# A change to a kernel

A Trainium2 kernel in raw Bass. Each change is traced through the code before it is run; then its result is given, and at the end why.

## The inputs

From the reference program:

~~~python
kernel_name = 'mk_lm_tower_d1_tok_ids256_r4_e57e85'
~~~

The reference program's inputs, by name, type and shape:

~~~text
x: int32 [32, 128]
fside_BS_continuous_positions: float32 [32, 128]
L0_tok_emb: float32 [64, 64]
L0_tok_locality_shapes: float32 [64, 4]
L0_tok_w1: float32 [128, 64, 7]
L0_tok_b1: float32 [128]
L0_tok_w2: float32 [64, 128, 5]
L0_tok_b2: float32 [64]
L0_tok_w3: float32 [1, 64, 3]
L0_tok_b3: float32 [1]
L0_tok_multiscale_widths: float32 [4]
L0_tok_scale_weights: float32 [4]
L0_attn_Wq: float32 [64, 512]
L0_attn_bq: float32 [512]
L0_attn_Wk: float32 [64, 512]
L0_attn_bk: float32 [512]
L0_attn_Wv: float32 [64, 512]
L0_attn_bv: float32 [512]
L0_attn_Wo: float32 [512, 64]
L0_attn_bo: float32 [64]
L0_ffn_Wq_pk: float32 [64, 512]
L0_ffn_pk_keys: float32 [2, 64, 8, 32]
L0_ffn_Wq: float32 [64, 512]
L0_ffn_keys_table: float32 [32768, 64]
L0_ffn_values_table: float32 [32768, 64]
L0_ffn_Wo: float32 [512, 64]
~~~

## The kernel

This version passes the check below. Parts that the changes do not touch are left out, as marked.

~~~python
import math
from contextlib import ExitStack
import numpy as np
import concourse.bass as bass
from concourse import mybir
F32 = mybir.dt.float32
I32 = mybir.dt.int32
U32 = mybir.dt.uint32
ALU = mybir.AluOpType
ACT = mybir.ActivationFunctionType
AX_X = mybir.AxisListType.X
B, S, D = 32, 128, 64
# ... lines 13 to 15 left out
NSC = 4
H = 8
LAT = 512
NK, DK = 64, 32
TOP = 16
# ... lines 21 to 26 stand in the diff
PHI_INT = 1618.0
TTT_SCALE = PHI_INT / 8.0
SIN_C = PHI * math.sqrt(2.0) * 51.85
COS_C = math.pi / PHI
ROUND = 12582912.0
TWO_PI = 6.283185
# ... lines 33 to 37 left out
LAST_RUNS = PAIRS_OF.index(1)
CONSTS = {}
_at = 0
for _name, _width in (("ident", 128), ("causal", S), ("candno", NCAND), ("headof", H), ("vocab", 1),
                      ("bytepos", 1), ("lneps", 1), ("halfpi", 1)):
# ... lines 43 to 49 stand in the diff
    p = np.arange(128)
    def put(name, value):
        a, b = CONSTS[name]
        c[:, a:b] = value
    put("ident", np.eye(128, dtype=np.float32))
# ... lines 55 to 63 left out
def build(nc, d):
    ctx = ExitStack()
    with ctx:
        def sb(name, shape, dt=F32):
            return ctx.enter_context(nc.sbuf_tensor(name, shape, dt))
        def sem(name):
            return ctx.enter_context(nc.semaphore(name))
# ... lines 71 to 78 left out
        neg_b3 = sb("neg_b3", [128, 1])
# ... lines 80 to 83 left out
        wq = sb("wq", [D + 1, LAT])
        wk = sb("wk", [D + 1, LAT])
        wv = sb("wv", [D + 1, LAT])
        wo = sb("wo", [128, 4, D])
        bo = sb("bo", [1, D])
        f_wq = sb("f_wq", [D, LAT])
        f_wpk = sb("f_wpk", [D, LAT])
        pkbd = sb("pkbd", [128, 4, 4 * NK])
        f_wo = sb("f_wo", [128, 4, D])
        ones = sb("ones", [1, 128])
        def const(name, parts=128):
            a, b = CONSTS[name]
            return cst[0:parts, a:b]
        ident = const("ident")
# ... lines 98 to 101 left out
        conv2 = sb("conv2", [C2, S + K3 - 1])
        looked = sb("looked", [128, D + 4])
        col = sb("col", [128, 24])
        (CENTER, ABSW, PHASE, ECTX, EAMP, CTX, AMP, SUM, MEAN, VAR, SD, RS, NEWT) = [
            col[:, i:i + 1] for i in range(13)]
# ... lines 107 to 120 left out
        h2 = sb("h2", [128, D])
        xc = sb("xc", [128, D])
        sq = sb("sq", [128, D])
        xn = sb("xn", [128, 128])
        xt = sb("xt", [D + 1, S])
        xt2 = sb("xt2", [D, S])
        qt = sb("qt", [128, 4, S])
        kt = sb("kt", [128, 4, S])
        vt = sb("vt", [128, LAT])
        big_a = sb("big_a", [128, H, S])
        big_b = sb("big_b", [128, H, S])
        big_c = sb("big_c", [128, H, S])
        big_d = sb("big_d", [128, H, S])
        big_i = sb("big_i", [128, H, S], I32)
        hstat = sb("hstat", [128, 4, H])
        attn_t = sb("attn_t", [128, H, S])
        ctx_t = sb("ctx_t", [128, 4, S])
# ... lines 138 to 146 left out
        picks = sb("picks", [128, H, TOP, NCAND])
        row_no = sb("row_no", [128, H, TOP])
        weight = sb("weight", [128, H, TOP])
        rows_t = sb("rows_t", [128, S], U32)
# ... lines 151 to 162 stand in the diff
        ps_s = ctx.enter_context(nc.psum_tensor("scores", [128, H, S], F32))
        ps_t = ctx.enter_context(nc.psum_tensor("turned", [128, H, S], F32))
        ps_kv = ctx.enter_context(nc.psum_tensor("kvsum", [128, S, H], F32))
        ps_conv1 = ps_a[:, 0:S]
        ps_conv2 = ps_a[0:C2, S:2 * S]
        ps_conv3 = ps_a[:, 2 * S:2 * S + 1]
        ps_look = ps_b[:, 0:D + 4]
# ... lines 170 to 214 stand in the diff
        dve_step, act_step, pool_step = sem("dve_step"), sem("act_step"), sem("pool_step")
        class Steps:
            def __init__(self, eng, own):
                self.eng, self.own, self.n = eng, own, 0
            def finish(self):
                self.settle()
                self.eng.sem_clear(self.own)
                self.n = 0
            def step(self, ins):
                ins.then_inc(self.own, 1)
                self.n += 1
            def settle(self):
                self.eng.wait_ge(self.own, self.n)
            def link(self, ins):
                self.step(ins)
                self.settle()
        weight_loads = [
# ... lines 232 to 241 left out
            (wo[:, :, :], d["wo"].rearrange("(c p) n -> p c n", p=128)), (bo[:, :], d["bo"][:, :]),
            (f_wq[:, :], d["f_wq"][:, :]), (f_wpk[:, :], d["f_wpk"][:, :]),
            (f_wo[:, :, :], d["f_wo"].rearrange("(c p) n -> p c n", p=128)),
        ]
        key_loads = [(pkbd[DK * (h % 4):DK * (h % 4 + 1), 2 * p + h // 4, NK * (h % 4):NK * (h % 4 + 1)],
# ... lines 247 to 313 stand in the diff
                act.wait_ge(turn_set, b + 1)
# ... lines 315 to 366 stand in the diff
            step, settle, link = own.step, own.settle, own.link
            V = nc.vector
            def over_keys(x):
                return x.unsqueeze(2).to_broadcast([128, H, S])
            def normalise(src, n, b):
                link(V.tensor_reduce(SUM, src, AX_X, ALU.add))
                link(V.tensor_scalar(MEAN, SUM, 1.0 / D, None, ALU.mult))
                link(V.tensor_scalar(xc[:, :], src, MEAN, None, ALU.subtract))
# ... lines 375 to 386 stand in the diff
                settle()
                for u in groups:
                    step(V.max_index(numbers[:, u, 0:8], out[:, u, 0:8], values[:, u, :]))
                    step(V.match_replace(spare[:, u, :], out[:, u, 0:8], values[:, u, :], LOWEST))
                settle()
                for u in groups:
                    step(V.max(out[:, u, 8:16], spare[:, u, :]))
                settle()
# ... lines 395 to 404 stand in the diff
                step(V.tensor_scalar(CENTER, looked[:, D:D + 1], 0.05, const("bytepos"), ALU.mult, ALU.add))
                link(V.scalar_tensor_tensor(ABSW, looked[:, D + 1:D + 2], -1.0, looked[:, D + 1:D + 2],
                                            ALU.mult, ALU.max))
                step(V.tensor_scalar(width[:, :], scale_width[:, :], ABSW, 1e-5, ALU.mult, ALU.add))
                step(V.tensor_scalar(PHASE, looked[:, D + 3:D + 4], 0.5, 0.25, ALU.mult, ALU.add))
                settle()
                step(V.reciprocal(rwidth[:, :], width[:, :]))
                dve.wait_ge(pos_in, 16 * (b + 1))
# ... lines 413 to 417 left out
                V.tensor_scalar(z[:, :, :], turn[:, :, :], -16.0, None, ALU.max).then_inc(z_set, 1)
                dve.wait_ge(z_set, b + 1)
                link(V.tensor_scalar(turn[:, :, :], z[:, :, :], PHASE, None, ALU.add))
                link(V.tensor_scalar(whole[:, :, :], turn[:, :, :], ROUND, -ROUND, ALU.add, ALU.add))
                V.tensor_tensor(turn[:, :, :], turn[:, :, :], whole[:, :, :], ALU.subtract).then_inc(turn_set, 1)
                dve.wait_ge(gate_exp, b + 1)
# ... lines 424 to 427 left out
                dve.wait_ge(gauss_done, b + 1)
                dve.wait_ge(wave_done, b + 1)
                link(V.tensor_tensor(wave[:, :, :], wave[:, :, :], gauss[:, :, :], ALU.mult))
                link(V.tensor_scalar(basis[:, :], wave[:, 0, :], coef[:, 0:1], None, ALU.mult))
                for s in range(1, NSC):
                    ins = V.scalar_tensor_tensor(basis[:, :], wave[:, s, :], coef[:, s:s + 1], basis[:, :],
                                                 ALU.mult, ALU.add)
                    if s < NSC - 1:
                        link(ins)
                ins.then_inc(amps_set, 1)
                dve.wait_ge(field_done, b + 1)
                link(V.tensor_copy(h1[:, :], ps_field))
# ... lines 440 to 445 stand in the diff
                link(V.tensor_copy(big_i[:, :, :], big_a[:, :, :]))
                link(V.tensor_tensor(big_b[:, :, :], big_i[:, :, :], big_a[:, :, :], ALU.is_gt))
                link(V.tensor_tensor(big_c[:, :, :], big_i[:, :, :], big_b[:, :, :], ALU.subtract))
                link(V.tensor_scalar(big_i[:, :, :], big_c[:, :, :], 1.0 / 3.0, 0.25, ALU.mult, ALU.add))
# ... lines 450 to 457 stand in the diff
                dve.wait_ge(exp_done, b + 1)
                link(V.tensor_reduce(hstat[:, 1, :], big_a[:, :, :], AX_X, ALU.add))
                link(V.reciprocal(hstat[:, 2, :], hstat[:, 1, :]))
                V.tensor_tensor(big_a[:, :, :], big_a[:, :, :], over_keys(hstat[:, 2, :]),
# ... lines 462 to 486 stand in the diff
                for src, dst in ((top, cand), (top_nof, cand_row)):
                    at = 0
                    for a in range(LAST_RUNS):
                        n = PAIRS_OF[a]
                        step(V.tensor_tensor(dst[:, :, at:at + n], src[:, H:2 * H, 0:n],
                                             src[:, 0:H, a:a + 1].to_broadcast([128, H, n]), ALU.add))
                        at += n
                    n = TOP - LAST_RUNS
                    step(V.tensor_tensor(dst[:, :, at:at + n], src[:, 0:H, LAST_RUNS:TOP],
                                         src[:, H:2 * H, 0:1].to_broadcast([128, H, n]), ALU.add))
                settle()
# ... lines 498 to 503 stand in the diff
                                     .to_broadcast([128, H * TOP, NCAND]),
                                     const("candno").unsqueeze(1).to_broadcast([128, H * TOP, NCAND]),
                                     ALU.is_equal))
                link(V.tensor_tensor(picks[:, :, :, :], picks[:, :, :, :],
                                     cand_row[:, :, :].unsqueeze(2).to_broadcast([128, H, TOP, NCAND]), ALU.mult))
                step(V.tensor_reduce(row_no[:, :, :].rearrange("p h r -> p (h r)"), flat, AX_X, ALU.add))
                dve.wait_ge(best_exp, b + 1)
                link(V.tensor_reduce(hstat[:, 0, :], weight[:, :, :], AX_X, ALU.add))
                link(V.reciprocal(hstat[:, 1, :], hstat[:, 0, :]))
                V.tensor_tensor(weight[:, :, :], weight[:, :, :],
                                hstat[:, 1, :].unsqueeze(2).to_broadcast([128, H, TOP]),
                                ALU.mult).then_inc(picks_set, 1)
                dve.wait_ge(picks_turned, b + 1)
                if not (isinstance(b, int) and b == 0):
# ... lines 518 to 577 stand in the diff
                ins.then_inc(conv1_sum, 1)
                mm(ps_look, onehot[:, K1 // 2:K1 // 2 + S], vocab_rows[:, :], start=True,
                   stop=True).then_inc(lookup_done, 1)
                pe.wait_ge(conv1_act, b + 1)
                for k in range(K2):
                    ins = mm(ps_conv2, w2[:, k, :], conv1[:, k:k + S], start=(k == 0), stop=(k == K2 - 1))
                ins.then_inc(conv2_sum, 1)
                pe.wait_ge(conv2_act, b + 1)
# ... lines 586 to 677 stand in the diff
    a = {k: np.asarray(v) for k, v in inputs.items()}
    consts, row_base = shape_constants()
    layout = {
        "ids": a["x"].reshape(-1),
# ... lines 682 to 712 left out
~~~

## The check

Each version is built for the chip and then run in the instruction-level simulator with its race detector on. The run must end, and the outputs must be finite and agree with the reference within bounds. A version can fail by a data race, a semaphore race, a deadlock, NaN or inf, wrong values, a read of memory that it has not written, or a refusal by the build. The simulator fills memory that was never written with NaN and refuses most reads of bytes that still belong to an earlier tile. The race detector takes semaphore waits and drains, with what follows from them, as order. Queue order serves between TensorE's matmuls and transposes, except in the row-tile case below; on another engine it does not order a compute instruction's write after an earlier compute instruction's read, whatever the distance. It also counts as data races, when nothing orders them, two engines on one PSUM bank and 32-partition quadrant, reads included; two matmuls from different row tiles of one tiling mode into one bank and quadrant; and two Pool instructions in which different Q7 cores both read or both write the same 16 partitions, the cores being counted from each operand's start partition. A wait on an engine's compute instruction covers its earlier compute instructions. Most reads of SBUF or PSUM bytes last written under another tensor's name are refused, padding included.

## Change 1, to the kernel above

~~~diff
--- before.py
+++ after.py
@@ -21,6 +21,7 @@
 ROWS = NK * NK
 GT = 16
 NG = S // GT
+LATE = (6, 7)
 KVW = 2 * D
 PHI = (1.0 + math.sqrt(5.0)) / 2.0
 PHI_INV = float(np.float32(1.0 / PHI))
@@ -43,7 +44,7 @@
     CONSTS[_name] = (_at, _at + _width)
     _at += _width
 NCONST = _at
-def slot(h):
+def score_slot(h):
     return 4 * (h % 2) + h // 2
 def shape_constants():
     c = np.zeros((128, NCONST), np.float32)
@@ -151,12 +152,19 @@
         weight_t = sb("weight_t", [128, S])
         rows_live = sb("rows_live", [128, S], U32)
         wmask = sb("wmask", [128, S, H])
-        xt2_live = sb("xt2_live", [D, S])
-        h2_live = sb("h2_live", [128, D])
+        xt2_1 = sb("xt2_1", [D, S])
+        h2_1 = sb("h2_1", [128, D])
+        xt2_2 = sb("xt2_2", [D, S])
+        h2_2 = sb("h2_2", [128, D])
         gat = sb("gat", [128, S, KVW])
         kvt = sb("kvt", [128, H, S])
         f_qt = sb("f_qt", [D, H, S])
         f_v = sb("f_v", [128, H, D])
+        f_a = sb("f_a", [128, H, S])
+        f_b = sb("f_b", [128, H, S])
+        f_stat = sb("f_stat", [128, 4, H])
+        f_t = sb("f_t", [128, H, S])
+        f_ctx = sb("f_ctx", [128, 4, S])
         out_sb = sb("out_sb", [128, D])
         ps = [ctx.enter_context(nc.psum_tensor(f"bank{i}", [128, 512], F32)) for i in range(2)]
         ps_a, ps_b = ps
@@ -170,45 +178,47 @@
         ps_field = ps_b[:, 128:128 + D]
         ps_xt = ps_b[:, 256:256 + S]
         ps_out = ps_b[:, 384:384 + D]
-        ps_no = ps_b[:, 0:128]
-        ps_w = ps_b[:, 128:256]
+        ps_no = ps_t[:, 0, :]
+        ps_w = ps_t[:, 1, :]
         ps_q = ps_s[:, 0:4, :]
         ps_k = ps_s[:, 4:8, :]
         ps_v = ps_t[:, 0:4, :].rearrange("p a b -> p (a b)")
         ps_ctx = ps_a[:, :].rearrange("p (c q) -> p c q", c=4)
         loaded = sem("loaded")
         ready = sem("ready")
-        ids_in, pos_in, stored = sem("ids_in"), sem("pos_in"), sem("stored")
+        ids_in, pos_in = sem("ids_in"), sem("pos_in")
+        stored = sem("stored")
         onehot_set, conv1_sum, lookup_done, conv1_act = (
             sem("onehot_set"), sem("conv1_sum"), sem("lookup_done"), sem("conv1_act"))
         conv2_sum, conv2_act, conv3_sum, gate_exp = (
             sem("conv2_sum"), sem("conv2_act"), sem("conv3_sum"), sem("gate_exp"))
-        looked_up = sem("looked_up")
-        z_set, turn_set, gauss_done, wave_done = sem("z_set"), sem("turn_set"), sem("gauss_done"), sem("wave_done")
+        looked_up, z_set, turn_set, gauss_done, wave_done = (
+            sem("looked_up"), sem("z_set"), sem("turn_set"), sem("gauss_done"), sem("wave_done"))
         amps_set, field_done = sem("amps_set"), sem("field_done")
+        var_set, sd_done = sem("var_set"), sem("sd_done")
         xn_set, xt_done, xt_copied = sem("xn_set"), sem("xt_done"), sem("xt_copied")
-        var_set, sd_done = sem("var_set"), sem("sd_done")
         qkv_done, q_copied, k_copied, v_copied = (
             sem("qkv_done"), sem("q_copied"), sem("k_copied"), sem("v_copied"))
-        scores_done, abs_done, shifted, exp_done = (
-            sem("scores_done"), sem("abs_done"), sem("shifted"), sem("exp_done"))
-        prob_set, damp_turn, damp_exp, damp_cos, damp_sin = (
-            sem("prob_set"), sem("damp_turn"), sem("damp_exp"), sem("damp_cos"), sem("damp_sin"))
-        damped, turned_done, turned_copied = sem("damped"), sem("turned_done"), sem("turned_copied")
+        scores_done, abs_done, scores_used, shifted, exp_done = (
+            sem("scores_done"), sem("abs_done"), sem("scores_used"), sem("shifted"), sem("exp_done"))
+        prob_set, damp_turn, damp_exp, damp_cos, damp_sin, damped = (
+            sem("prob_set"), sem("damp_turn"), sem("damp_exp"), sem("damp_cos"), sem("damp_sin"), sem("damped"))
+        turned_done, turned_copied = sem("turned_done"), sem("turned_copied")
         ctx_done, ctx_copied, out_done = sem("ctx_done"), sem("ctx_copied"), sem("out_done")
         pkq_done, pkq_copied, sim_done = sem("pkq_done"), sem("pkq_copied"), sem("sim_done")
         best_shifted, best_exp, picks_set, picks_turned = (
             sem("best_shifted"), sem("best_exp"), sem("picks_set"), sem("picks_turned"))
         rows_ready = sem("rows_ready")
         rows_taken = sem("rows_taken")
-        handed = sem("handed")
         landed = [sem(f"landed{g}") for g in range(NG)]
+        wmask_set = sem("wmask_set")
         group_used = [sem(f"group_used{g}") for g in range(NG)]
+        kept = sem("kept")
         kv_copied = sem("kv_copied")
         fq_done, fq_copied, fv_done, fv_copied = (
             sem("fq_done"), sem("fq_copied"), sem("fv_done"), sem("fv_copied"))
-        fsim_done, fshifted, fexp_done, fprob_set = (
-            sem("fsim_done"), sem("fshifted"), sem("fexp_done"), sem("fprob_set"))
+        fsim_done, fsim_used, fshifted, fexp_done, fprob_set = (
+            sem("fsim_done"), sem("fsim_used"), sem("fshifted"), sem("fexp_done"), sem("fprob_set"))
         fturned_done, fturned_copied, fctx_done, fctx_copied, fout_done, out_set = (
             sem("fturned_done"), sem("fturned_copied"), sem("fctx_done"), sem("fctx_copied"),
             sem("fout_done"), sem("out_set"))
@@ -247,67 +257,77 @@
                       d["pk"][p, h]) for p in range(2) for h in range(H)]
         N_LOADS = 16 * (len(weight_loads) + len(key_loads))
         block = ctx.enter_context(nc.Block())
+        def stages(b):
+            return {"search": b < B, "field": b < B - 1, "combine": 1 <= b <= B, "rear": 2 <= b <= B + 1}
+        FULL = {"search": True, "field": True, "combine": True, "rear": True}
+        LOOP = (2, B - 1)
+        def run_slots(eng, slot):
+            for b in range(LOOP[0]):
+                slot(b, **stages(b))
+            with eng.Fori(*LOOP) as b:
+                slot(b, **FULL)
+            for b in range(LOOP[1], B + 2):
+                slot(b, **stages(b))
         @block.sync
         def _(sp):
             def load(b):
                 sp.dma_start(ids[:, :], d["ids"][bass.ds(b * S, S)].partition_broadcast(VOCAB)).then_inc(ids_in, 16)
                 sp.dma_start(pos[:, :], d["pos"][bass.ds(b * S, S)].partition_broadcast(128)).then_inc(pos_in, 16)
-            def load_next(b):
-                sp.wait_ge(onehot_set, b)
-                sp.wait_ge(z_set, b)
-                load(b)
-            def store(b):
-                sp.wait_ge(out_set, b + 1)
-                sp.dma_start(d["out"][bass.ds(b * S, S), :], out_sb[:, :]).then_inc(stored, 16)
+            def slot(b, search, field, combine, rear):
+                if field:
+                    sp.wait_ge(onehot_set, b + 1)
+                    sp.wait_ge(z_set, b + 1)
+                    load(b + 1)
+                if rear:
+                    sp.wait_ge(out_set, b - 1)
+                    sp.dma_start(d["out"][bass.ds((b - 2) * S, S), :], out_sb[:, :]).then_inc(stored, 16)
             load(0)
             for dst, src in weight_loads:
                 sp.dma_start(dst, src).then_inc(loaded, 16)
             sp.wait_ge(ready, 1)
             for dst, src in key_loads:
                 sp.dma_start(dst, src).then_inc(loaded, 16)
-            with sp.Fori(1, B) as b:
-                load_next(b)
-                store(b - 1)
-            store(B - 1)
-            sp.wait_ge(stored, 16 * B)
+            run_slots(sp, slot)
+            sp.wait_ge(stored, 16 * (B + 1))
         @block.gpsimd
         def _(pool):
             own = Steps(pool, pool_step)
-            def gather(b):
+            def gather(b, first=False):
                 pool.wait_ge(rows_ready, b + 1)
-                if not (isinstance(b, int) and b == 0):
+                if not first:
                     for g in range(NG):
                         pool.wait_ge(landed[g], 16 * GT * b)
-                own.step(pool.tensor_tensor(rows_live[:, :], rows_t[:, :],
+                own.link(pool.tensor_tensor(rows_live[:, :], rows_t[:, :],
                                             row_base[:, :].to_broadcast([128, S]), ALU.add))
-                own.settle()
                 pool.sem_inc(rows_taken, 1)
                 for g in range(NG):
                     own.settle()
-                    if not (isinstance(b, int) and b == 0):
+                    if not first:
                         pool.wait_ge(group_used[g], b)
                     for t in range(g * GT, (g + 1) * GT):
                         pool.indirect_dma_start(
                             gat[:, t, :], None, d["table"][:, :],
                             bass.IndirectOffsetOnAxis(rows_live[:, t:t + 1], 0)).then_inc(landed[g], 16)
                 own.finish()
+            pool.sem_inc(stored, 16)
             pool.wait_ge(loaded, N_LOADS)
-            gather(0)
+            gather(0, first=True)
             with pool.Fori(1, B) as b:
                 gather(b)
         @block.scalar
         def _(act):
             own = Steps(act, act_step)
             A = nc.scalar.activation
-            def front(b):
+            def convolve(b):
                 act.wait_ge(conv1_sum, b + 1)
                 A(conv1[:, K2 // 2:K2 // 2 + S], ps_conv1, ACT.Gelu, bias=b1[:, 0:1]).then_inc(conv1_act, 1)
                 act.wait_ge(conv2_sum, b + 1)
                 A(conv2[:, K3 // 2:K3 // 2 + S], ps_conv2, ACT.Gelu, bias=b2[:, 0:1]).then_inc(conv2_act, 1)
+            def field_rest(b):
+                act.wait_ge(conv3_sum, b + 1)
+                own.step(A(ECTX, ps_conv3, ACT.Exp, scale=-1.0, bias=neg_b3[:, 0:1]))
                 act.wait_ge(looked_up, b + 1)
-                own.step(A(EAMP, looked[:, D + 2:D + 3], ACT.Exp, scale=-1.0))
-                act.wait_ge(conv3_sum, b + 1)
-                A(ECTX, ps_conv3, ACT.Exp, scale=-1.0, bias=neg_b3[:, 0:1]).then_inc(gate_exp, 1)
+                A(EAMP, looked[:, D + 2:D + 3], ACT.Exp, scale=-1.0).then_inc(gate_exp, 1)
                 act.wait_ge(z_set, b + 1)
                 own.link(A(gauss[:, :, :], z[:, :, :], ACT.Square))
                 A(gauss[:, :, :], gauss[:, :, :], ACT.Exp, scale=-0.5).then_inc(gauss_done, 1)
@@ -315,52 +335,66 @@
                 A(wave[:, :, :], turn[:, :, :], ACT.Sin, scale=TWO_PI).then_inc(wave_done, 1)
                 act.wait_ge(var_set, 2 * b + 1)
                 A(SD, VAR, ACT.Sqrt, scale=1.0 / D, bias=const("lneps")).then_inc(sd_done, 1)
-                act.wait_ge(qkv_done, b + 1)
-                A(qt[:, :, :], ps_q, ACT.Copy).then_inc(q_copied, 1)
-                A(vt[:, :], ps_v, ACT.Copy).then_inc(v_copied, 1)
-                act.wait_ge(scores_done, b + 1)
-                A(big_a[:, :, :], ps_s[:, :, :], ACT.Abs, scale=TTT_SCALE).then_inc(abs_done, 1)
-                act.wait_ge(shifted, b + 1)
-                A(big_a[:, :, :], big_d[:, :, :], ACT.Exp).then_inc(exp_done, 1)
-                act.wait_ge(prob_set, b + 1)
-                own.link(A(big_c[:, :, :], big_a[:, :, :], ACT.Square))
-                A(big_c[:, :, :], big_c[:, :, :], ACT.Exp, scale=-1.0 / PHI).then_inc(damp_exp, 1)
-                A(big_d[:, :, :], big_a[:, :, :], ACT.Sin, scale=-COS_C, bias=const("halfpi")).then_inc(damp_cos, 1)
-                act.wait_ge(damp_turn, b + 1)
-                A(big_b[:, :, :], big_b[:, :, :], ACT.Sin, scale=TWO_PI).then_inc(damp_sin, 1)
-                act.wait_ge(turned_done, b + 1)
-                A(attn_t[:, :, :], ps_t[:, :, :], ACT.Copy).then_inc(turned_copied, 1)
-                act.wait_ge(ctx_done, b + 1)
-                A(ctx_t[:, :, :], ps_ctx, ACT.Copy).then_inc(ctx_copied, 1)
-                act.wait_ge(var_set, 2 * b + 2)
-                A(SD, VAR, ACT.Sqrt, scale=1.0 / D, bias=const("lneps")).then_inc(sd_done, 1)
-                act.wait_ge(pkq_done, b + 1)
-                A(ctx_t[:, :, :], ps_ctx, ACT.Copy).then_inc(pkq_copied, 1)
-                act.wait_ge(best_shifted, b + 1)
-                A(weight[:, :, :], weight[:, :, :], ACT.Exp).then_inc(best_exp, 1)
-                own.finish()
-            def rear(b):
+            def keep_sums(r, n):
                 half = S // 2
-                for n in range(2):
-                    act.wait_ge(group_used[(n + 1) * NG // 2 - 1], b + 1)
-                    A(kvt[:, :, n * half:(n + 1) * half],
-                      ps_kv[:, n * half:(n + 1) * half, :].rearrange("p t h -> p h t"),
-                      ACT.Copy).then_inc(kv_copied, 1)
-                act.wait_ge(fv_done, b + 1)
-                A(f_v[:, :, :], ps_t[:, :, D:KVW], ACT.Copy).then_inc(fv_copied, 1)
-                act.wait_ge(fshifted, b + 1)
-                A(big_b[:, :, :], big_a[:, :, :], ACT.Exp).then_inc(fexp_done, 1)
-                act.wait_ge(fturned_done, b + 1)
-                A(attn_t[:, :, :], ps_t[:, :, :], ACT.Copy).then_inc(fturned_copied, 1)
-                act.wait_ge(fctx_done, b + 1)
-                A(ctx_t[:, :, :], ps_ctx, ACT.Copy).then_inc(fctx_copied, 1)
+                act.wait_ge(group_used[(n + 1) * NG // 2 - 1], r + 1)
+                A(kvt[:, :, n * half:(n + 1) * half],
+                  ps_kv[:, n * half:(n + 1) * half, :].rearrange("p t h -> p h t"),
+                  ACT.Copy).then_inc(kv_copied, 1)
+            def slot(b, search, field, combine, rear):
+                r = b - 2
+                if search:
+                    act.wait_ge(qkv_done, b + 1)
+                    A(qt[:, :, :], ps_q, ACT.Copy).then_inc(q_copied, 1)
+                    A(vt[:, :], ps_v, ACT.Copy).then_inc(v_copied, 1)
+                    act.wait_ge(scores_done, b + 1)
+                    A(big_a[:, :, :], ps_s[:, :, :], ACT.Abs, scale=TTT_SCALE).then_inc(abs_done, 1)
+                if rear:
+                    keep_sums(r, 0)
+                if search:
+                    act.wait_ge(shifted, b + 1)
+                    A(big_a[:, :, :], big_d[:, :, :], ACT.Exp).then_inc(exp_done, 1)
+                    act.wait_ge(prob_set, b + 1)
+                    own.link(A(big_c[:, :, :], big_a[:, :, :], ACT.Square))
+                    A(big_c[:, :, :], big_c[:, :, :], ACT.Exp, scale=-1.0 / PHI).then_inc(damp_exp, 1)
+                    act.wait_ge(damp_turn, b + 1)
+                    A(big_b[:, :, :], big_b[:, :, :], ACT.Sin, scale=TWO_PI).then_inc(damp_sin, 1)
+                    A(big_d[:, :, :], big_a[:, :, :], ACT.Sin, scale=-COS_C, bias=const("halfpi")).then_inc(damp_cos, 1)
+                if rear:
+                    keep_sums(r, 1)
+                    act.wait_ge(fv_done, r + 1)
+                    A(f_v[:, :, :], ps_t[:, :, D:KVW], ACT.Copy).then_inc(fv_copied, 1)
+                if search:
+                    act.wait_ge(turned_done, b + 1)
+                    A(attn_t[:, :, :], ps_t[:, :, :], ACT.Copy).then_inc(turned_copied, 1)
+                    act.wait_ge(ctx_done, b + 1)
+                    A(ctx_t[:, :, :], ps_ctx, ACT.Copy).then_inc(ctx_copied, 1)
+                    act.wait_ge(var_set, 2 * b + 2)
+                    A(SD, VAR, ACT.Sqrt, scale=1.0 / D, bias=const("lneps")).then_inc(sd_done, 1)
+                    act.wait_ge(pkq_done, b + 1)
+                    A(ctx_t[:, :, :], ps_ctx, ACT.Copy).then_inc(pkq_copied, 1)
+                if rear:
+                    act.wait_ge(fshifted, r + 1)
+                    A(f_b[:, :, :], f_a[:, :, :], ACT.Exp).then_inc(fexp_done, 1)
+                    act.wait_ge(fturned_done, r + 1)
+                    A(f_t[:, :, :], ps_t[:, :, :], ACT.Copy).then_inc(fturned_copied, 1)
+                    act.wait_ge(fctx_done, r + 1)
+                    A(f_ctx[:, :, :], ps_ctx, ACT.Copy).then_inc(fctx_copied, 1)
+                if field:
+                    convolve(b + 1)
+                if search:
+                    act.wait_ge(best_shifted, b + 1)
+                    A(weight[:, :, :], weight[:, :, :], ACT.Exp).then_inc(best_exp, 1)
+                if field:
+                    field_rest(b + 1)
+                if own.n:
+                    own.finish()
             act.wait_ge(loaded, N_LOADS)
             act.wait_ge(ready, 2)
-            front(0)
-            with act.Fori(1, B) as b:
-                front(b)
-                rear(b - 1)
-            rear(B - 1)
+            convolve(0)
+            field_rest(0)
+            own.finish()
+            run_slots(act, slot)
         @block.vector
         def _(dve):
             own = Steps(dve, dve_step)
@@ -375,12 +409,11 @@
                 link(V.tensor_tensor(sq[:, :], xc[:, :], xc[:, :], ALU.mult))
                 V.tensor_reduce(VAR, sq[:, :], AX_X, ALU.add).then_inc(var_set, 1)
                 dve.wait_ge(sd_done, 2 * b + n + 1)
-                link(V.reciprocal(RS, SD))
+                step(V.reciprocal(RS, SD))
                 link(V.tensor_scalar(VAR, VAR, 1.0 / D, LN_EPS, ALU.mult, ALU.add))
                 link(V.tensor_scalar(NEWT, RS, RS, VAR, ALU.mult, ALU.mult))
                 link(V.tensor_scalar(NEWT, NEWT, -0.5, 1.5, ALU.mult, ALU.add))
-                link(V.tensor_tensor(RS, RS, NEWT, ALU.mult))
-                V.tensor_scalar(xn[:, 0:D], xc[:, :], RS, None, ALU.mult).then_inc(xn_set, 1)
+                V.tensor_scalar(xn[:, 0:D], xc[:, :], RS, NEWT, ALU.mult, ALU.mult).then_inc(xn_set, 1)
             def best16(groups, values, spare, out, numbers):
                 for u in groups:
                     step(V.max(out[:, u, 0:8], values[:, u, :]))
@@ -395,10 +428,11 @@
                 for u in groups:
                     step(V.max_index(numbers[:, u, 8:16], out[:, u, 8:16], spare[:, u, :]))
                 settle()
-            def front(b):
+            def one_hot(b):
                 dve.wait_ge(ids_in, 16 * (b + 1))
                 V.tensor_scalar(onehot[:, K1 // 2:K1 // 2 + S], ids[:, :], const("vocab", VOCAB), None,
                                 ALU.is_equal).then_inc(onehot_set, 1)
+            def field(b):
                 dve.wait_ge(lookup_done, b + 1)
                 V.tensor_copy(looked[:, :], ps_look).then_inc(looked_up, 1)
                 dve.wait_ge(looked_up, b + 1)
@@ -440,6 +474,7 @@
                 normalise(h1[:, :], 0, b)
                 dve.wait_ge(xt_done, 2 * b + 1)
                 V.tensor_copy(xt[0:D, :], ps_xt[0:D, :]).then_inc(xt_copied, 1)
+            def lattice_weights(b):
                 dve.wait_ge(qkv_done, b + 1)
                 V.tensor_copy(kt[:, :, :], ps_k).then_inc(k_copied, 1)
                 dve.wait_ge(abs_done, b + 1)
@@ -450,8 +485,9 @@
                 link(V.scalar_tensor_tensor(big_b[:, :, :], big_i[:, :, :], 3.0, big_c[:, :, :],
                                             ALU.mult, ALU.is_equal))
                 link(V.tensor_scalar(big_b[:, :, :], big_b[:, :, :], PHI_INV - 1.0, 1.0, ALU.mult, ALU.add))
-                link(V.scalar_tensor_tensor(big_c[:, :, :], ps_s[:, :, :], 0.125, big_b[:, :, :],
-                                            ALU.mult, ALU.mult))
+                V.scalar_tensor_tensor(big_c[:, :, :], ps_s[:, :, :], 0.125, big_b[:, :, :],
+                                       ALU.mult, ALU.mult).then_inc(scores_used, 1)
+                dve.wait_ge(scores_used, b + 1)
                 link(V.tensor_reduce(hstat[:, 0, :], big_c[:, :, :], AX_X, ALU.max))
                 V.tensor_tensor(big_d[:, :, :], big_c[:, :, :], over_keys(hstat[:, 0, :]),
                                 ALU.subtract).then_inc(shifted, 1)
@@ -462,25 +498,29 @@
                                 ALU.mult).then_inc(prob_set, 1)
                 dve.wait_ge(prob_set, b + 1)
                 link(V.tensor_scalar(big_b[:, :, :], big_a[:, :, :], SIN_C / (2 * math.pi), None, ALU.mult))
-                link(V.tensor_scalar(attn_t[:, :, :], big_b[:, :, :], ROUND, -ROUND, ALU.add, ALU.add))
-                V.tensor_tensor(big_b[:, :, :], big_b[:, :, :], attn_t[:, :, :],
+                link(V.tensor_scalar(big_i[:, :, :].bitcast(F32), big_b[:, :, :], ROUND, -ROUND, ALU.add, ALU.add))
+                V.tensor_tensor(big_b[:, :, :], big_b[:, :, :], big_i[:, :, :].bitcast(F32),
                                 ALU.subtract).then_inc(damp_turn, 1)
+            def damp(b):
                 dve.wait_ge(damp_exp, b + 1)
                 dve.wait_ge(damp_sin, b + 1)
                 link(V.tensor_tensor(big_b[:, :, :], big_b[:, :, :], big_c[:, :, :], ALU.mult))
                 dve.wait_ge(damp_cos, b + 1)
                 link(V.tensor_tensor(big_b[:, :, :], big_b[:, :, :], big_d[:, :, :], ALU.add))
                 V.tensor_tensor(big_a[:, :, :], big_a[:, :, :], big_b[:, :, :], ALU.mult).then_inc(damped, 1)
+            def second_norm(b):
                 dve.wait_ge(out_done, b + 1)
                 link(V.tensor_tensor(h2[:, :], h1[:, :], ps_out, ALU.add))
                 normalise(h2[:, :], 1, b)
                 dve.wait_ge(xt_done, 2 * b + 2)
                 V.tensor_copy(xt2[:, :], ps_xt[0:D, :]).then_inc(xt_copied, 1)
+            sims = big_b[:, :, :].rearrange("p h s -> p (h s)").rearrange("p (u k) -> p u k", k=NK)
+            spare = big_c[:, :, :].rearrange("p h s -> p (h s)").rearrange("p (u k) -> p u k", k=NK)
+            def best_of_sides(b):
                 dve.wait_ge(sim_done, b + 1)
-                sims = big_b[:, :, :].rearrange("p h s -> p (h s)").rearrange("p (u k) -> p u k", k=NK)
-                spare = big_c[:, :, :].rearrange("p h s -> p (h s)").rearrange("p (u k) -> p u k", k=NK)
                 link(V.tensor_copy(big_b[:, :, :], ps_s[:, :, :]))
                 best16(range(2 * H), sims, spare, top, top_no)
+            def best_pairs(b):
                 step(V.tensor_copy(top_nof[:, 0:H, :], top_no[:, 0:H, :]))
                 step(V.tensor_scalar(top_nof[:, H:2 * H, :], top_no[:, H:2 * H, :], float(NK), None, ALU.mult))
                 settle()
@@ -498,6 +538,7 @@
                 best16(range(H), cand, cand2, best, best_no)
                 V.tensor_tensor(weight[:, :, :], best[:, :, :], best[:, :, 0:1].to_broadcast([128, H, TOP]),
                                 ALU.subtract).then_inc(best_shifted, 1)
+            def row_numbers(b):
                 link(V.tensor_copy(best_nof[:, :, :], best_no[:, :, :]))
                 flat = picks[:, :, :, :].rearrange("p h r c -> p (h r) c")
                 link(V.tensor_tensor(flat, best_nof[:, :, :].rearrange("p h r -> p (h r)").unsqueeze(2)
@@ -518,60 +559,86 @@
                     dve.wait_ge(rows_taken, b)
                 step(V.tensor_copy(weight_t[:, :], ps_w))
                 V.tensor_copy(rows_t[:, :], ps_no).then_inc(rows_ready, 1)
-                own.finish()
-            def rear(b):
-                dve.wait_ge(fq_done, b + 1)
-                V.tensor_scalar(f_qt[:, :, :], ps_s[0:D, :, :], 0.125, None, ALU.mult).then_inc(fq_copied, 1)
-                dve.wait_ge(fsim_done, b + 1)
-                link(V.tensor_tensor(big_c[:, :, :], ps_s[:, :, :],
-                                     const("causal").unsqueeze(1).to_broadcast([128, H, S]), ALU.add))
-                link(V.tensor_reduce(hstat[:, 0, :], big_c[:, :, :], AX_X, ALU.max))
-                V.tensor_tensor(big_a[:, :, :], big_c[:, :, :], over_keys(hstat[:, 0, :]),
-                                ALU.subtract).then_inc(fshifted, 1)
-                dve.wait_ge(fexp_done, b + 1)
-                link(V.tensor_reduce(hstat[:, 1, :], big_b[:, :, :], AX_X, ALU.add))
-                link(V.reciprocal(hstat[:, 2, :], hstat[:, 1, :]))
-                V.tensor_tensor(big_a[:, :, :], big_b[:, :, :], over_keys(hstat[:, 2, :]),
-                                ALU.mult).then_inc(fprob_set, 1)
-                dve.wait_ge(fout_done, b + 1)
-                if not (isinstance(b, int) and b == 0):
-                    dve.wait_ge(stored, 16 * b)
-                V.tensor_tensor(out_sb[:, :], h2_live[:, :], ps_out, ALU.add).then_inc(out_set, 1)
-                own.finish()
-            def hand_over(b):
-                dve.wait_ge(rows_ready, b + 1)
-                if not (isinstance(b, int) and b == 0):
-                    dve.wait_ge(out_set, b)
-                step(V.tensor_copy(h2_live[:, :], h2[:, :]))
-                step(V.tensor_copy(xt2_live[:, :], xt2[:, :]))
-                V.tensor_tensor(wmask[:, :, :], weight_t[:, :].unsqueeze(2).to_broadcast([128, S, H]),
-                                const("headof").unsqueeze(1).to_broadcast([128, S, H]),
-                                ALU.mult).then_inc(handed, 1)
+            def slot(b, search, field_, combine, rear):
+                r = b - 2
+                if rear:
+                    step(V.tensor_copy(h2_2[:, :], h2_1[:, :]))
+                    step(V.tensor_copy(xt2_2[:, :], xt2_1[:, :]))
+                    settle()
+                if combine:
+                    step(V.tensor_copy(h2_1[:, :], h2[:, :]))
+                    step(V.tensor_copy(xt2_1[:, :], xt2[:, :]))
+                if rear or combine:
+                    settle()
+                    dve.sem_inc(kept, 1)
+                if search:
+                    lattice_weights(b)
+                if combine:
+                    if not (isinstance(b, int) and b == 1):
+                        dve.wait_ge(group_used[NG - 1], b - 1)
+                    V.tensor_tensor(wmask[:, :, :], weight_t[:, :].unsqueeze(2).to_broadcast([128, S, H]),
+                                    const("headof").unsqueeze(1).to_broadcast([128, S, H]),
+                                    ALU.mult).then_inc(wmask_set, 1)
+                if search:
+                    damp(b)
+                if rear:
+                    dve.wait_ge(fq_done, r + 1)
+                    V.tensor_scalar(f_qt[:, :, :], ps_s[0:D, :, :], 0.125, None, ALU.mult).then_inc(fq_copied, 1)
+                if search:
+                    second_norm(b)
+                if rear:
+                    dve.wait_ge(fsim_done, r + 1)
+                    V.tensor_tensor(f_b[:, :, :], ps_s[:, :, :],
+                                    const("causal").unsqueeze(1).to_broadcast([128, H, S]),
+                                    ALU.add).then_inc(fsim_used, 1)
+                    dve.wait_ge(fsim_used, r + 1)
+                    link(V.tensor_reduce(f_stat[:, 0, :], f_b[:, :, :], AX_X, ALU.max))
+                    V.tensor_tensor(f_a[:, :, :], f_b[:, :, :], over_keys(f_stat[:, 0, :]),
+                                    ALU.subtract).then_inc(fshifted, 1)
+                if search:
+                    best_of_sides(b)
+                if rear:
+                    dve.wait_ge(fexp_done, r + 1)
+                    link(V.tensor_reduce(f_stat[:, 1, :], f_b[:, :, :], AX_X, ALU.add))
+                    link(V.reciprocal(f_stat[:, 2, :], f_stat[:, 1, :]))
+                    V.tensor_tensor(f_a[:, :, :], f_b[:, :, :], over_keys(f_stat[:, 2, :]),
+                                    ALU.mult).then_inc(fprob_set, 1)
+                if field_:
+                    one_hot(b + 1)
+                if search:
+                    best_pairs(b)
+                if rear:
+                    dve.wait_ge(fout_done, r + 1)
+                    dve.wait_ge(stored, 16 * (r + 1))
+                    V.tensor_tensor(out_sb[:, :], h2_2[:, :], ps_out, ALU.add).then_inc(out_set, 1)
+                    dve.wait_ge(out_set, r + 1)
+                if search:
+                    row_numbers(b)
+                if field_:
+                    field(b + 1)
                 own.finish()
             step(V.memset(onehot[:, :], 0.0))
             step(V.memset(conv1[:, :], 0.0))
+            step(V.memset(conv2[:, :], 0.0))
             step(V.memset(xn[:, :], 0.0))
-            step(V.memset(conv2[:, :], 0.0))
             step(V.memset(xt[D:D + 1, :], 1.0))
             step(V.memset(ones[:, :], 1.0))
             V.memset(pkbd[:, :, :], 0.0).then_inc(ready, 1)
             dve.wait_ge(loaded, N_LOADS)
             step(V.tensor_tensor(scale_w2[:, :], scale_weight[:, :], scale_weight[:, :], ALU.mult))
             V.tensor_scalar(neg_b3[:, :], b3[:, :], -1.0, None, ALU.mult).then_inc(ready, 1)
+            settle()
+            one_hot(0)
+            field(0)
             own.finish()
-            front(0)
-            hand_over(0)
-            with dve.Fori(1, B) as b:
-                front(b)
-                rear(b - 1)
-                hand_over(b)
-            rear(B - 1)
+            run_slots(dve, lambda b, search, field, combine, rear: slot(b, search, field, combine, rear))
         @block.tensor
         def _(pe):
             mm = nc.tensor.matmul
+            turn_ = nc.tensor.transpose
             def fixed_wait_first():
                 pe.wait_ge(ready, 2)
-            def front(b):
+            def convolve(b):
                 pe.wait_ge(onehot_set, b + 1)
                 for k in range(K1):
                     ins = mm(ps_conv1, w1[:, k, :], onehot[:, k:k + S], start=(k == 0), stop=(k == K1 - 1))
@@ -586,92 +653,122 @@
                 for k in range(K3):
                     ins = mm(ps_conv3, conv2[:, k:k + S], w3[:, k:k + 1], start=(k == 0), stop=(k == K3 - 1))
                 ins.then_inc(conv3_sum, 1)
+            def field_rest(b):
                 pe.wait_ge(amps_set, b + 1)
                 mm(ps_field, basis[:, :], amps[:, :], start=True, stop=True).then_inc(field_done, 1)
                 pe.wait_ge(xn_set, 2 * b + 1)
-                nc.tensor.transpose(ps_xt, xn[:, :], ident).then_inc(xt_done, 1)
-                pe.wait_ge(xt_copied, 2 * b + 1)
-                for c in range(4):
-                    mm(ps_q[:, c, :], wq[:, 128 * c:128 * (c + 1)], xt[:, :], start=True, stop=True)
-                    mm(ps_k[:, c, :], wk[:, 128 * c:128 * (c + 1)], xt[:, :], start=True, stop=True)
-                mm(ps_v, xt[:, :], wv[:, :], start=True, stop=True).then_inc(qkv_done, 1)
-                pe.wait_ge(q_copied, b + 1)
-                pe.wait_ge(k_copied, b + 1)
-                for h in range(H):
-                    at = D * (h % 2)
-                    ins = mm(ps_s[:, slot(h), :], qt[at:at + D, h // 2, :], kt[at:at + D, h // 2, :],
-                             start=True, stop=True)
-                ins.then_inc(scores_done, 1)
-                pe.wait_ge(v_copied, b + 1)
-                pe.wait_ge(damped, b + 1)
-                for h in range(H):
-                    ins = nc.tensor.transpose(ps_t[:, h, :], big_a[:, slot(h), :], ident)
-                ins.then_inc(turned_done, 1)
-                pe.wait_ge(turned_copied, b + 1)
-                for h in range(H):
-                    at = D * (h % 2)
-                    ins = mm(ps_ctx[at:at + D, h // 2, :], vt[:, D * h:D * (h + 1)], attn_t[:, h, :],
-                             start=True, stop=True)
-                ins.then_inc(ctx_done, 1)
-                pe.wait_ge(ctx_copied, b + 1)
-                for c in range(4):
-                    mm(ps_out, ctx_t[:, c, :], wo[:, c, :], start=(c == 0), stop=False)
-                mm(ps_out, ones[:, :], bo[:, :], start=False, stop=True).then_inc(out_done, 1)
-                pe.wait_ge(xn_set, 2 * b + 2)
-                nc.tensor.transpose(ps_xt, xn[:, :], ident).then_inc(xt_done, 1)
-                pe.wait_ge(xt_copied, 2 * b + 2)
-                for c in range(4):
-                    ins = mm(ps_ctx[:, c, :], f_wpk[:, 128 * c:128 * (c + 1)], xt2[:, :], start=True, stop=True)
-                ins.then_inc(pkq_done, 1)
-                pe.wait_ge(pkq_copied, b + 1)
-                for c in range(4):
-                    ins = mm(ps_s[:, 2 * c:2 * c + 2, :].rearrange("p a b -> p (a b)"), ctx_t[:, c, :],
-                             pkbd[:, c, :], start=True, stop=True)
-                ins.then_inc(sim_done, 1)
-                pe.wait_ge(picks_set, b + 1)
-                nc.tensor.transpose(ps_no, row_no[:, :, :].rearrange("p h r -> p (h r)"), ident)
-                nc.tensor.transpose(ps_w, weight[:, :, :].rearrange("p h r -> p (h r)"),
-                                    ident).then_inc(picks_turned, 1)
-            def rear(b):
-                fixed_wait_first()
-                pe.wait_ge(handed, b + 1)
-                for h in range(H):
-                    ins = mm(ps_s[0:D, h, :], f_wq[:, D * h:D * (h + 1)], xt2_live[:, :], start=True, stop=True)
-                ins.then_inc(fq_done, 1)
-                for g in range(NG):
+                turn_(ps_xt, xn[:, :], ident).then_inc(xt_done, 1)
+            def sum_rows(b, groups):
+                for g in groups:
                     pe.wait_ge(landed[g], 16 * GT * (b + 1))
                     for t in range(g * GT, (g + 1) * GT):
                         ins = mm(ps_kv[:, t, :], gat[:, t, :], wmask[:, t, :], start=True, stop=True)
                     ins.then_inc(group_used[g], 1)
-                pe.wait_ge(kv_copied, 2 * b + 2)
-                for h in range(H):
-                    ins = nc.tensor.transpose(ps_t[:, h, :], kvt[:, h, :], ident)
-                ins.then_inc(fv_done, 1)
-                pe.wait_ge(fq_copied, b + 1)
-                for h in range(H):
-                    ins = mm(ps_s[:, h, :], f_qt[:, h, :], kvt[0:D, h, :], start=True, stop=True)
-                ins.then_inc(fsim_done, 1)
-                pe.wait_ge(fv_copied, b + 1)
-                pe.wait_ge(fprob_set, b + 1)
-                for h in range(H):
-                    ins = nc.tensor.transpose(ps_t[:, h, :], big_a[:, h, :], ident)
-                ins.then_inc(fturned_done, 1)
-                pe.wait_ge(fturned_copied, b + 1)
-                for h in range(H):
-                    at = D * (h % 2)
-                    ins = mm(ps_ctx[at:at + D, h // 2, :], f_v[:, h, :], attn_t[:, h, :], start=True, stop=True)
-                ins.then_inc(fctx_done, 1)
-                pe.wait_ge(fctx_copied, b + 1)
-                for c in range(4):
-                    ins = mm(ps_out, ctx_t[:, c, :], f_wo[:, c, :], start=(c == 0), stop=(c == 3))
-                ins.then_inc(fout_done, 1)
+            def slot(b, search, field, combine, rear):
+                r = b - 2
+                if search:
+                    pe.wait_ge(xt_copied, 2 * b + 1)
+                    for c in range(4):
+                        mm(ps_q[:, c, :], wq[:, 128 * c:128 * (c + 1)], xt[:, :], start=True, stop=True)
+                        mm(ps_k[:, c, :], wk[:, 128 * c:128 * (c + 1)], xt[:, :], start=True, stop=True)
+                    mm(ps_v, xt[:, :], wv[:, :], start=True, stop=True).then_inc(qkv_done, 1)
+                    pe.wait_ge(q_copied, b + 1)
+                    pe.wait_ge(k_copied, b + 1)
+                    for h in range(H):
+                        at = D * (h % 2)
+                        ins = mm(ps_s[:, score_slot(h), :], qt[at:at + D, h // 2, :], kt[at:at + D, h // 2, :],
+                                 start=True, stop=True)
+                    ins.then_inc(scores_done, 1)
+                if rear:
+                    sum_rows(r, LATE)
+                    if search:
+                        pe.wait_ge(v_copied, b + 1)
+                    else:
+                        pe.wait_ge(rows_ready, B)
+                    pe.wait_ge(kv_copied, 2 * r + 2)
+                    for h in range(H):
+                        ins = turn_(ps_t[:, h, :], kvt[:, h, :], ident)
+                    ins.then_inc(fv_done, 1)
+                    fixed_wait_first()
+                    if search:
+                        pe.wait_ge(scores_used, b + 1)
+                    pe.wait_ge(kept, b)
+                    for h in range(H):
+                        ins = mm(ps_s[0:D, h, :], f_wq[:, D * h:D * (h + 1)], xt2_2[:, :], start=True, stop=True)
+                    ins.then_inc(fq_done, 1)
+                    pe.wait_ge(fv_copied, r + 1)
+                if search:
+                    pe.wait_ge(v_copied, b + 1)
+                    pe.wait_ge(damped, b + 1)
+                    for h in range(H):
+                        ins = turn_(ps_t[:, h, :], big_a[:, score_slot(h), :], ident)
+                    ins.then_inc(turned_done, 1)
+                    pe.wait_ge(turned_copied, b + 1)
+                    for h in range(H):
+                        at = D * (h % 2)
+                        ins = mm(ps_ctx[at:at + D, h // 2, :], vt[:, D * h:D * (h + 1)], attn_t[:, h, :],
+                                 start=True, stop=True)
+                    ins.then_inc(ctx_done, 1)
+                    pe.wait_ge(ctx_copied, b + 1)
+                    for c in range(4):
+                        mm(ps_out, ctx_t[:, c, :], wo[:, c, :], start=(c == 0), stop=False)
+                    mm(ps_out, ones[:, :], bo[:, :], start=False, stop=True).then_inc(out_done, 1)
+                if rear:
+                    pe.wait_ge(fq_copied, r + 1)
+                    for h in range(H):
+                        ins = mm(ps_s[:, h, :], f_qt[:, h, :], kvt[0:D, h, :], start=True, stop=True)
+                    ins.then_inc(fsim_done, 1)
+                if search:
+                    pe.wait_ge(xn_set, 2 * b + 2)
+                    turn_(ps_xt, xn[:, :], ident).then_inc(xt_done, 1)
+                    pe.wait_ge(xt_copied, 2 * b + 2)
+                    for c in range(4):
+                        ins = mm(ps_ctx[:, c, :], f_wpk[:, 128 * c:128 * (c + 1)], xt2[:, :], start=True, stop=True)
+                    ins.then_inc(pkq_done, 1)
+                    pe.wait_ge(pkq_copied, b + 1)
+                    if rear:
+                        pe.wait_ge(fsim_used, r + 1)
+                    else:
+                        pe.wait_ge(scores_used, b + 1)
+                    for c in range(4):
+                        ins = mm(ps_s[:, 2 * c:2 * c + 2, :].rearrange("p a b -> p (a b)"), ctx_t[:, c, :],
+                                 pkbd[:, c, :], start=True, stop=True)
+                    ins.then_inc(sim_done, 1)
+                if rear:
+                    pe.wait_ge(fprob_set, r + 1)
+                    for h in range(H):
+                        ins = turn_(ps_t[:, h, :], f_a[:, h, :], ident)
+                    ins.then_inc(fturned_done, 1)
+                    pe.wait_ge(fturned_copied, r + 1)
+                    for h in range(H):
+                        at = D * (h % 2)
+                        ins = mm(ps_ctx[at:at + D, h // 2, :], f_v[:, h, :], f_t[:, h, :], start=True, stop=True)
+                    ins.then_inc(fctx_done, 1)
+                    pe.wait_ge(fctx_copied, r + 1)
+                    for c in range(4):
+                        ins = mm(ps_out, f_ctx[:, c, :], f_wo[:, c, :], start=(c == 0), stop=(c == 3))
+                    ins.then_inc(fout_done, 1)
+                early = [g for g in range(NG) if g not in LATE]
+                if combine:
+                    pe.wait_ge(wmask_set, b)
+                    sum_rows(b - 1, early[:-1])
+                if field:
+                    if rear:
+                        pe.wait_ge(out_set, r + 1)
+                    convolve(b + 1)
+                if search:
+                    pe.wait_ge(picks_set, b + 1)
+                    turn_(ps_no, row_no[:, :, :].rearrange("p h r -> p (h r)"), ident)
+                    turn_(ps_w, weight[:, :, :].rearrange("p h r -> p (h r)"), ident).then_inc(picks_turned, 1)
+                if combine:
+                    sum_rows(b - 1, early[-1:])
+                if field:
+                    field_rest(b + 1)
             pe.wait_ge(loaded, N_LOADS)
             pe.wait_ge(ready, 2)
-            front(0)
-            with pe.Fori(1, B) as b:
-                front(b)
-                rear(b - 1)
-            rear(B - 1)
+            convolve(0)
+            field_rest(0)
+            run_slots(pe, slot)
 def kernel(**inputs):
     import concourse.bacc as bacc
     from concourse.bass_utils import run_bass_kernel_spmd as run
~~~

### Trace

1. The diff in order.
- LATE = (6, 7); slot becomes score_slot.
- New SBUF: xt2_1/h2_1, xt2_2/h2_2, f_a, f_b, f_stat, f_t, f_ctx.
- ps_no and ps_w move from ps_b to ps_t[:, 0] and ps_t[:, 1].
- Semaphores scores_used, fsim_used, wmask_set and kept are new; handed goes.
- run_slots peels b = 0, 1, loops b = 2..30, peels 31..33.
- SP loads b+1 and stores b-2. Pool adds 16 to `stored`.
- ACT, DVE and PE interleave search(b), rear r = b-2, combine(b-1) and field(b+1).
- normalise folds RS and NEWT into one op; the rounding scratch moves from attn_t to big_i bitcast.

2. Stage bounds, B = 32. Slots 0 and 1 have no rear, 1 has combine; 2..30 are FULL (field needs b < 31); 31 has search, combine, rear; 32 combine and rear; 33 rear. Loads cover 0..31 and rears r = 0..31. The DVE lambda passes `field` positionally to `field_`. Counts agree.

3. `stored`: can the Pool increment meet a wrong wait? DVE waits `16 * (r + 1)`. At r = 0 that is 16, and store 0 cannot be issued before out_set reaches 1, which follows the wait, so only Pool's 16 can meet it. At r = 1, 32 needs Pool plus all of store 0. SP ends on 528 = 16 + 32*16. The Trainium skill advises dedicating a DMA semaphore that is 0 at first DMA use; here the value is 16, but every wait needs the full sum, so no partial completion passes.

4. normalise. `step(V.reciprocal(RS, SD))` is followed by a link on VAR, whose settle covers both. ACT's read of VAR precedes sd_done. NEWT is linked twice before xn = xc*RS*NEWT, the same product as before. Both pointer scalars are fp32.

5. Handing over h2/xt2. Slot 2 copies _1 (batch 0) to _2, settles, copies h2 (batch 1) to _1, settles, then increments kept to 2; PE waits `kept, b` = 2. At 33 kept is 33. Was xt2_2 still being read by PE? DVE waited fq_done in the previous slot. h2_2 was last read by the out add, and `dve.wait_ge(out_set, r + 1)` follows it.

6. wmask and sums. Slot 1 writes wmask(0), early groups 0..5 of batch 0 are summed in slot 1, and groups 6 and 7 in slot 2. Can DVE overwrite wmask in slot 2 first? It waits group_used[7] >= 1, which the LATE sum of r = 0 supplies. At slot 32 it needs 31 and r = 30 gives 31. weight_t is written by row_numbers(b) after wmask's read, with many settles between.

7. ps_kv banks: 64 t per bank. ACT's half 0 copy in slot b waits group_used[3], complete since slot b-1, while PE may write groups 6 and 7 in the other bank. Half 1 waits group 7. PE waits kv_copied 2r+2 before the next early sums. kvt is rewritten by ACT after its previous-slot fshifted wait, which follows fsim_done.

8. Pool. gather(b) waits group_used[g] >= b: groups 6 and 7 wait for PE slot b+1's LATE sums of b-1, and are used in slot b+2. Groups 0..5 were released in slot b. Does row_numbers(b), waiting rows_taken b, close a cycle? gather(b-1) needs gather(b-2) landed, which needs PE's LATE sums in slot b-1. That lies behind, so no cycle.

9. ps_s in a full slot. q/k/v start after xt_copied 2b+1, a DVE event after the previous best_of_sides copy. Scores follow q_copied and k_copied; ACT and DVE read separate banks there. score_slot puts row tile 0 in bank 0 and row tile 64 in bank 1. fq follows scores_used, itself after abs_done; fsim follows fq_copied; sim follows fsim_used, or scores_used without a rear. In slot 32, rows_ready 32 stands behind the last read; in slot 33, fprob_set of slot 32 does.

10. ps_t. v, kvt turn, big_a turn, f_a turn and picks follow each other across v_copied, fv_copied, turned_copied, fturned_copied; picks are read by DVE before field(b+1), whose xt_copied gates the next v. Slot 31 has no field, and slot 32's rows_ready 32 covers it: the increment rides on the rows_t copy, after the weight_t one.

11. ps_a and ps_b. ctx, pkq, fctx are each copied by ACT with a PE wait before the next writer; conv(b+1) follows fctx_copied. Is conv3 read before ctx of the next slot? ECTX precedes gate_exp, which DVE waits before xt_copied. In ps_b, lookup follows `pe.wait_ge(out_set, r + 1)`. Slot 31 skips that wait; the next fout in slot 32 follows kept 32, which DVE posts after the slot 31 out add. Closed.

12. Deadlock by order in a full slot. DVE: lattice_weights, wmask, damp, f_qt, second_norm, f softmax, best_of_sides, fexp, one_hot, best_pairs, out, row_numbers, field. PE: scores, LATE, kvt turn, fq, turn, ctx, out, fsim, pkq, sim, f turn, fout, early, convolve, picks, group 5, field_rest. ACT reaches keep half 1 after damp_turn, which needs nothing later from PE. second_norm needs xt_done, which PE issues after fsim, whose fq_copied DVE posted earlier. ACT convolves before waiting best_shifted, so PE's conv1_act wait is met; convolve needs out_set, which does not need best_exp. picks_turned comes after convolve. No cycle.

13. Remaining buffers. f_a is rewritten after DVE waited fout_done of r-1; f_b passes DVE to ACT to DVE by fshifted and fexp_done; f_t, f_ctx, f_v are each written behind a *_done that follows their previous PE reads. big_i bitcast keeps its tensor name and is linked before its read. big_d is written by Sin after prob_set, past its Exp read. gate_exp on EAMP covers the earlier ECTX.

14. Space. Growth is 512+256+3*4096+128+2048, about 15 KiB. The full total cannot be formed from the printed lines; the printed large tensors (gat 64 KiB, the big ones 20, and others) leave room. PSUM stays at eight banks.

15. Forecast: nothing traced fails. The riskiest access is wmask, shared by groups 6 and 7 across a slot boundary, closed by `dve.wait_ge(group_used[NG - 1], b - 1)`; next is the pre-charged `stored`, closed by full-sum waits. The version is expected to pass.

Verdict before the run: it passes the check (chance of passing: 82 in 100).

### Result

The version passed the check.

## Why change 1 passed

A near version failed with a data race:

~~~text
PsumBankConflict: PSUM bank conflict (core 0): PE WRITE(turned) and the earlier DVE READ(turned) both use PSUM bank 4, partitions 0-31, and nothing orders them: the earlier instruction is DVE instruction #7410 and engine PE is only synchronized with DVE instructions through #7408.
Prior Instruction I-2519 : DVE TensorCopy out=[dt.uint32@rows_t_set:[[128, 128], [1, 128]]] in=[dt.float32@turned_set:[[1024, 128], [1, 128]]]  update:S[rows_ready]++1
[cut]
~~~

From that version to this one:

~~~diff
--- before.py
+++ after.py
@@ -684,4 +684,6 @@
                     if search:
                         pe.wait_ge(v_copied, b + 1)
+                    else:
+                        pe.wait_ge(rows_ready, B)
                     pe.wait_ge(kv_copied, 2 * r + 2)
                     for h in range(H):
~~~

The most breakable place is `turned` (`ps_t`), because this change moves `ps_no` and `ps_w` there from `ps_b`. Their last reads are DVE's copies to `weight_t` and `rows_t`; the next writer is PE's `ps_v` matmul in a slot with `search`, and in slot 32 PE's transposes of `kvt` into `ps_t`.

With `search`, the order is indirect: `field(b)` on DVE runs after `row_numbers(b - 1)`, and PE waits `xt_copied` before the slot's first writes. Slot 31 has no field stage, so slot 32 has no such link, and `pe.wait_ge(kept, b)` comes only after those transposes. The line that holds is `pe.wait_ge(rows_ready, B)`: the 32nd increment rides on the `rows_t` copy, and a wait on it covers the earlier `weight_t` copy.

The near version lacks exactly that `else`. Its message names the `rows_t` copy, #7410, against a PE write to bank 4, with PE synchronized only through #7408, likely the `picks_set` multiply. The PE instruction is cut; it is likely slot 32's `kvt` transpose.

The deciding rule is the message's: two engines on one PSUM bank and quadrant, reads included, need an order. The Trainium skill's PSUM page agrees and calls it a hardware error on the chip. A simulator pass does not settle the chip.

The trace in hindsight. Step 10 decided it: "slot 32's rows_ready 32 covers it: the increment rides on the rows_t copy", which is the very line the near version lacks. The final step ranked `wmask` and `stored` as riskiest, while the near run broke at `turned`; both closings still hold on the printed lines. Recounts agree: 16 + 32*16 = 528, kept 33 at slot 33, 15232 bytes of growth. Step 14's "leave room" rests on left-out shapes such as `NCAND`; the build settles that doubt. The pass also settles, for the simulator, the deadlock question of step 12.

To carry over. When a software-pipelined loop is peeled and a PSUM region is moved to a shared tensor, check in each drain slot that dropped stages did not carry the only wait ordering the last read before the next TensorE write.
